# A change to a kernel

A Trainium2 kernel in raw Bass. Each change is traced through the code before it is run; then its result is given, and at the end why.

## The inputs

From the reference program:

~~~python
kernel_name = 'mk_metaformer_d1_conv_nchw512_r4_ecfa96'
~~~

The reference program's inputs, by name, type and shape:

~~~text
x: float32 [4, 128, 16, 16]
L0_conv_norm_g: float32 [128]
L0_conv_norm_b: float32 [128]
L0_conv_in_proj_w: float32 [128, 32]
L0_conv_conv_w: float32 [64, 4]
L0_conv_conv_b: float32 [64]
L0_conv_x_proj_w: float32 [34, 64]
L0_conv_dt_proj_w: float32 [64, 2]
L0_conv_dt_proj_b: float32 [64]
L0_conv_A_log: float32 [64, 16]
L0_conv_D_param: float32 [64]
L0_conv_out_proj_w: float32 [32, 64]
L0_conv_proj_w: float32 [128, 128]
L0_conv_proj_b: float32 [128]
L0_conv_skip_scale: float32 [1]
L0_ffn_router_w: float32 [16, 128]
L0_ffn_gate_w: float32 [16, 128, 256]
L0_ffn_up_w: float32 [16, 128, 256]
L0_ffn_down_w: float32 [16, 256, 128]
~~~

## The kernel

This version passes the check below. Parts that the changes do not touch are left out, as marked.

~~~python
from contextlib import ExitStack
import numpy as np
import concourse.bass as bass
from concourse import mybir
P = 128
BATCH, C, T = 4, 128, 256
CHUNKS, DM, DI = 4, 32, 64
PAIRS = CHUNKS // 2
NS = 16
RANK = 2
TAPS = 4
E, F = 16, 256
FH = F // P
HALVES = 2
N = BATCH * T // HALVES
GROUPS = HALVES * PAIRS
DTK = 2 * RANK + 1
LN2 = float(np.log(2.0))
LOG1P = (2.00000001, 0.66666317, 0.40024839, 0.27961494, 0.28174741)
BLK = N // P
EPS_IN, EPS = 1e-6, 1e-5
WCH = 2
CHUNKS_W = 2 * E // WCH
SCAN0, SCAN1 = 0, PAIRS * NS
STEPS = GROUPS * NS
POOL0 = 3 * NS
POOL_SLOTS = 20
STAGES = 6
ACT_ROUNDS = 6
PIECES = 9
F32, F32R, U32 = mybir.dt.float32, mybir.dt.float32r, mybir.dt.uint32
ALU, ACT = mybir.AluOpType, mybir.ActivationFunctionType
COLS = {}
_at = 0
for _name, _width in (("norm_g", 1), ("norm_b", 1), ("proj_b", 1), ("skip", 1), ("conv_w", TAPS), ("conv_b", 1),
                      ("D", 1), ("A_log", NS), ("in_x", P), ("in_z", P), ("bc", P), ("dt_in", 2 * RANK),
                      ("dt_out", P), ("out", 2 * DM), ("proj", P), ("router", E)):
    COLS[_name] = (_at, _at + _width)
    _at += _width
NPACK = _at
def build(nc, x, params, gate_w, up_w, down_w, out):
    with ExitStack() as ctx:
        def sb(name, shape, dt=F32):
            return ctx.enter_context(nc.sbuf_tensor(name, shape, dt))
        bank = [ctx.enter_context(nc.psum_tensor(f"bank{i}", [P, N], F32)) for i in range(8)]
        STATE_SUM = (7, 6, 7)
        BACK = ((4, 5), (2, 3))
        YSUM, SPREAD = 6, 7
        GATE, UP = (4, 0), (5, 1)
        def b_bank(k):
            return (2, 1)[k % 2] if k < POOL0 else 2
        def c_bank(k):
            return (3, 0)[k % 2] if k < POOL0 else 3
        def dt_bank(gr):
            return 3 + gr if gr else 0
        def before(bank_of, k):
            return max((j + 1 for j in range(k) if bank_of(j) == bank_of(k)), default=0)
        X = sb("X", [P, HALVES, N])
        par = sb("par", [P, NPACK])
        W_hi = [sb("Wg_hi", [P, E, F], F32R), sb("Wu_hi", [P, E, F], F32R)]
        W_lo = [sb("Wg_lo", [P, E, F], F32R), sb("Wu_lo", [P, E, F], F32R)]
        Wd = sb("Wd", [P, E, FH, C])
        mean_w = sb("mean_w", [P, P])
        var_in_w = sb("var_in_w", [P, P])
# ... lines 65 to 70 left out
        A = sb("A", [P, NS])
        xm = sb("xm", [P, HALVES, N])
        sq = sb("sq", [P, HALVES, N])
        chk = sb("chk", [P, HALVES, N])
        xc = sb("xc", [P, GROUPS, N])
        zs = sb("zs", [P, GROUPS, N])
        dt = sb("dt", [P, GROUPS, N])
        dtx = sb("dtx", [P, GROUPS, N])
        BC = sb("BC", [P, GROUPS, N], F32R)
        y = sb("y", [P, GROUPS, N])
        ring = sb("ring", [P, 3 + 3 + 2 + 3 + 2, N])
        u, Bs, h, hc, dA = ring[:, 0:3], ring[:, 3:6], ring[:, 6:8], ring[:, 8:11], ring[:, 11:13]
        L = sb("L", [P, BLK, E])
# ... lines 84 to 90 left out
        CE = sb("CE", [P // 2, HALVES, N], F32R)
# ... lines 92 to 95 left out
        xs = xc[:, 0, :]
        th = dt[:, 0:FH]
        hid = (y[:, 0:FH], zs[:, 0:FH])
        tn = xm
        dtr = ring[0:DTK, 5:5 + GROUPS]
        lr = y
        lw = dtx
        stages = [ring[:, 9 + i] for i in range(4)] + [sq[:, hb] for hb in range(HALVES)]
        def stage(c):
            return stages[c % STAGES].rearrange("p (e f) -> p e f", f=F)
        eps_in, eps, zero, mln2, rest_row = (cst[:, i:i + 1] for i in range(5))
        def p(name):
            a, b = COLS[name]
            return par[:, a:b]
        names = ("x_in0 x_in1 par_in wd_in const0 const1 ident_r sel0 sel1 sel_r sele_r A_r cen_r sq_r mean_r var_r ln_r "
                 "rstd_r norm_r chk_r xi_r z_r conv_r xc_r zs_r bc_r dtraw_r dtr_r dtp_r bch_r bcl_r abs_r lz_r lw_r "
                 "lq_r lp_r dt_r dtx_r pB pC Bs_r dA_r u_r scan_r hc_r red_r acc_r yg_r y_r op_r y2_r y3_r "
                 "pj_r x1_r tn_r tnh_r tnl_r lg_r L_r top_r topi_r topf_r dif_r ex_r sum_r w0_r w1_r eq_r ow_r ce_r "
                 "tr_r ceh_r cel_r ceb_r xs_r xsh_r xsl_r g_r up_r th_r m_r hid_r yd_r res_r out_d "
                 "w_hi w_hi2 w_lo rest0").split() + [f"w_in{c}" for c in range(CHUNKS_W)]
        S = {n: ctx.enter_context(nc.semaphore(n)) for n in names}
        def acc_count(k):
            return sum(1 for i in range(POOL0, k) if i % NS)
        def beside(slot):
            steps = [i for i in range(POOL_SLOTS) if i % 5 != 4]
            if slot in steps:
                return POOL0 + steps.index(slot)
            return STEPS if slot == POOL_SLOTS else None
        def back_pieces(e):
            first = POOL_SLOTS // FH + 1
            i, room = e - first, E - first
            return range(PIECES * i // room, PIECES * (i + 1) // room) if i >= 0 else ()
        block = ctx.enter_context(nc.Block())
        @block.sync
        def _(sp):
            for hb in range(HALVES):
                sp.dma_start(X[:, hb, :].rearrange("p (b t) -> p b t", t=T),
                             x[2 * hb:2 * hb + 2].rearrange("b c t -> c b t")).then_inc(S[f"x_in{hb}"], 16)
            for c in range(CHUNKS_W):
                if c >= STAGES:
                    sp.wait_ge(S["w_lo"], c - STAGES + 1)
                elif c >= STAGES - HALVES:
                    sp.wait_ge(S["norm_r"], c - (STAGES - HALVES) + 1)
                src = (gate_w, up_w)[c * WCH // E][c * WCH % E:c * WCH % E + WCH]
                sp.dma_start(stage(c), src.rearrange("e h f -> h e f"))\
                    .then_inc(S[f"w_in{c}"], 16)
                if c == 5:
                    sp.dma_start(Wd[:], down_w.rearrange("e (f p) h -> p e f h", p=P)).then_inc(S["wd_in"], 16)
            for hb in range(HALVES):
                sp.wait_ge(S["res_r"], hb + 1)
                sp.dma_start(out[2 * hb:2 * hb + 2].rearrange("b c t -> c b t"),
                             X[:, hb, :].rearrange("p (b t) -> p b t", t=T)).then_inc(S["out_d"], 16)
            sp.wait_ge(S["out_d"], 16 * HALVES)
        @block.gpsimd
        def _(pool):
# ... lines 151 to 156 left out
            for row in (32, 96):
                pool.wait_ge(S["rest0"], 1 + row // 96)
                g.memset(cst[row:row + 32, 4:5], -1.0).then_inc(S["rest0"], 1)
            pool.wait_ge(S["rest0"], 3)
            g.memset(unit[:], 0.0).then_inc(S["sel0"], 1)
            pool.wait_ge(S["sel0"], 1)
            for q in range(4):
                v = unit[32 * q:32 * q + 32, :]
                g.affine_select(out=v, in_=v, compare_op=ALU.not_equal, fill=1.0, base=0,
                                pattern=[[-1, 32]], channel_multiplier=1).then_inc(S["sel1"], 1)
            pool.wait_ge(S["sel1"], 4)
            g.memset(dtr, 1.0).then_inc(S["const1"], 1)
            g.memset(cpad[:], 0.0).then_inc(S["const1"], 1)
            g.iota(iota_e[:], pattern=[[0, BLK], [1, E]], base=0, channel_multiplier=0,
                   allow_small_or_imprecise_dtypes=True).then_inc(S["const1"], 1)
            g.memset(ident[:], 0.0).then_inc(S["sel0"], 1)
            pool.wait_ge(S["sel0"], 2)
            g.affine_select(out=ident[:], in_=ident[:], compare_op=ALU.not_equal, fill=1.0, base=0,
                            pattern=[[-1, P]], channel_multiplier=1).then_inc(S["ident_r"], 1)
            def split_rest(c):
                if c < ACT_ROUNDS:
                    pool.wait_ge(S["w_hi"], c + 1)
                else:
                    pool.wait_ge(S["w_hi2"], c - ACT_ROUNDS + 1)
                w, es = c * WCH // E, slice(c * WCH % E, c * WCH % E + WCH)
                g.tensor_tensor(W_lo[w][:, es], stage(c),
                                W_hi[w][:, es].bitcast(F32), ALU.subtract).then_inc(S["w_lo"], 1)
            for c in range(CHUNKS_W - 4):
                split_rest(c)
            def scan_source(gr):
                pool.wait_ge(S["dt_r"], gr + 1)
                g.tensor_tensor(dtx[:, gr, :], dt[:, gr, :], xc[:, gr, :], ALU.mult).then_inc(S["dtx_r"], 1)
            def scan_input(k):
                pool.wait_ge(S["Bs_r"], k + 1)
                if k >= 3:
                    pool.wait_ge(S["scan_r"], 2 * (k - 2))
                g.tensor_tensor(u[:, k % 3], dtx[:, k // NS, :], Bs[:, k % 3], ALU.mult).then_inc(S["u_r"], 1)
            def add_state(k):
                if k > POOL0:
                    pool.wait_ge(S["hc_r"], k + 1)
                    pool.wait_ge(S["acc_r"], acc_count(k))
                    g.tensor_tensor(y[:, k // NS, :], y[:, k // NS, :], hc[:, k % 3], ALU.add).then_inc(S["acc_r"], 1)
            def split_scaled(k):
                pool.wait_ge(S["xsh_r"], k + 1)
                if k >= 2:
                    pool.wait_ge(S["up_r"], FH * (k - 1))
                g.tensor_tensor(xs_lo[:, k % 2, :], xs, xs_hi[:, k % 2, :].bitcast(F32), ALU.subtract)\
                    .then_inc(S["xsl_r"], 1)
            scan_source(0)
            for c in range(CHUNKS_W - 4, CHUNKS_W):
                split_rest(c)
            for k in range(SCAN0, POOL0):
                if k % NS == 0:
                    pool.wait_ge(S["dtx_r"], k // NS + 1)
                scan_input(k)
                if k % 6 == 5 and k // 6 + 1 < GROUPS:
                    scan_source(k // 6 + 1)
            pool.wait_ge(S["dtx_r"], GROUPS)
            scan_input(POOL0)
            split_scaled(0)
            for slot in range(FH * E):
                k = beside(slot)
                if k is not None:
                    if k + 1 < STEPS:
                        scan_input(k + 1)
                    add_state(k - 1)
                if slot % FH == 0 and slot // FH + 1 < E:
                    split_scaled(slot // FH + 1)
            for e in range(E):
                split_scaled(E + e)
        @block.scalar
        def _(act):
            a = nc.scalar
            act.dma_start(par[:], params).then_inc(S["par_in"], 16)
            a.preload_act_table_set("natural_log_exp_and_others")
            act.wait_ge(S["par_in"], 16)
            act.wait_ge(S["const0"], 6)
            a.activation(A[:], p("A_log"), ACT.Exp, bias=zero).then_inc(S["A_r"], 1)
            def square(hb, n):
                act.wait_ge(S["cen_r"], n + 1)
                a.activation(sq[:, hb, :], xm[:, hb, :], ACT.Square, bias=zero).then_inc(S["sq_r"], 1)
            def inverse_std(hb, n, b, bias):
                act.wait_ge(S["var_r"], n + 1)
                a.activation(sq[:, hb, :], bank[b][:], ACT.Ln, bias=bias).then_inc(S["ln_r"], 1)
                act.wait_ge(S["ln_r"], n + 1)
                a.activation(sq[:, hb, :], sq[:, hb, :], ACT.Exp, scale=-0.5, bias=zero).then_inc(S["rstd_r"], 1)
            def round_weights(c):
                act.wait_ge(S[f"w_in{c}"], 16)
                w, es = c * WCH // E, slice(c * WCH % E, c * WCH % E + WCH)
                a.activation(W_hi[w][:, es], stage(c), ACT.Copy)\
                    .then_inc(S["w_hi"], 1)
            for hb in range(HALVES):
                square(hb, hb)
            for hb in range(HALVES):
                inverse_std(hb, hb, 2 + hb, eps_in)
            a.preload_act_table_set("silu_and_others")
            def copy_rank(gr):
                act.wait_ge(S["dtraw_r"], gr + 1)
                a.activation(dtr[0:2 * RANK, gr, :], bank[gr][0:2 * RANK, :], ACT.Copy).then_inc(S["dtr_r"], 1)
            def round_bc(gr):
                act.wait_ge(S["bc_r"], gr + 1)
                a.activation(BC[:, gr, :], bank[4 + gr][:], ACT.Copy).then_inc(S["bch_r"], 1)
            def softplus_terms(gr):
                act.wait_ge(S["dtp_r"], gr + 1)
                a.activation(dt[:, gr, :], bank[dt_bank(gr)][:], ACT.Abs, bias=zero).then_inc(S["abs_r"], 1)
                act.wait_ge(S["abs_r"], gr + 1)
                a.activation(dt[:, gr, :], dt[:, gr, :], ACT.Sigmoid, scale=-1.0, bias=mln2).then_inc(S["lz_r"], 1)
                act.wait_ge(S["lz_r"], gr + 1)
                a.activation(lw[:, gr, :], dt[:, gr, :], ACT.Square, bias=zero).then_inc(S["lw_r"], 1)
            def gate_z(gr):
                act.wait_ge(S["z_r"], gr + 1)
                a.activation(zs[:, gr, :], bank[gr][:], ACT.Silu, bias=zero).then_inc(S["zs_r"], 1)
            def convolved(gr):
                hb, q = divmod(gr, PAIRS)
                act.wait_ge(S["conv_r"], TAPS * PAIRS * hb + (TAPS - 1) * PAIRS + q + 1)
                a.activation(xc[:, gr, :], y[:, gr, :], ACT.Silu, bias=p("conv_b")).then_inc(S["xc_r"], 1)
# ... lines 273 to 286 left out
            for gr in (2, 3):
                convolved(gr)
            a.preload_act_table_set("sigmoid_and_others")
            softplus_terms(0)
            for gr in (2, 3):
                copy_rank(gr)
                round_bc(gr)
            for gr in range(1, GROUPS):
                softplus_terms(gr)
            a.preload_act_table_set("natural_log_exp_and_others")
            def copy_b(k):
                act.wait_ge(S["pB"], k + 1)
                if k >= 3:
                    act.wait_ge(S["u_r"], k - 2)
                a.activation(Bs[:, k % 3], bank[b_bank(k)][:], ACT.Copy).then_inc(S["Bs_r"], 1)
            def decay(k):
                if k >= 2:
                    act.wait_ge(S["scan_r"], 2 * (k - 1))
                s = k % NS
                a.activation(dA[:, k % 2], dt[:, k // NS, :], ACT.Exp, scale=A[:, s:s + 1], bias=zero)\
                    .then_inc(S["dA_r"], 1)
            def scan_step(k):
                if k + 3 < STEPS:
                    copy_b(k + 3)
                if k + 2 < STEPS:
                    decay(k + 2)
            act.wait_ge(S["A_r"], 2)
            act.wait_ge(S["w_lo"], CHUNKS_W)
            act.wait_ge(S["dt_r"], 1)
            for k in range(3):
                copy_b(k)
            for k in range(2):
                decay(k)
            for k in range(SCAN0, SCAN1):
                if (k + 2) % NS == 0:
                    act.wait_ge(S["dt_r"], (k + 2) // NS + 1)
                scan_step(k)
            def back(hb, i):
                bk = BACK[hb]
                if i == 2:
                    square(hb, HALVES + 2 * hb)
                if i in (3, 6):
                    a.preload_act_table_set("natural_log_exp_and_others")
                if i == 3:
                    inverse_std(hb, HALVES + 2 * hb, bk[0], eps)
                if i == 5:
                    square(hb, HALVES + 2 * hb + 1)
                if i == 6:
                    inverse_std(hb, HALVES + 2 * hb + 1, bk[1], eps)
                    act.wait_ge(S["tn_r"], hb + 1)
                    a.activation(tn_hi[:, hb, :], tn[:, hb, :], ACT.Copy).then_inc(S["tnh_r"], 1)
                if i == 7:
                    act.wait_ge(S["dif_r"], hb + 1)
                    a.activation(e1[:], e1[:], ACT.Exp, bias=zero).then_inc(S["ex_r"], 1)
                if i == 8:
                    act.wait_ge(S["tr_r"], BLK * (hb + 1))
                    a.activation(CE[:, hb, :], bank[bk[1]][0:64, :], ACT.Copy).then_inc(S["ceh_r"], 1)
            def round_scaled(k):
                act.wait_ge(S["xs_r"], k + 1)
                if k >= 2:
                    act.wait_ge(S["up_r"], FH * (k - 1))
                a.activation(xs_hi[:, k % 2, :], xs, ACT.Copy).then_inc(S["xsh_r"], 1)
            def gate_tanh(k, f):
                act.wait_ge(S["g_r"], FH * k + f + 1)
                if k:
                    act.wait_ge(S["hid_r"], FH * (k - 1) + f + 1)
                a.activation(th[:, f, :], bank[GATE[f]][:], ACT.Tanh, scale=0.5, bias=zero).then_inc(S["th_r"], 1)
            for k in range(SCAN1, POOL0):
                scan_step(k)
                if k % 2:
                    back(0, (k - SCAN1) // 2)
            back(0, PIECES - 1)
            a.preload_act_table_set("exp_and_others")
            round_scaled(0)
            for k in range(HALVES * E):
                for f in range(FH):
                    gate_tanh(k, f)
                    j = beside(FH * k + f)
                    if j is not None and j < STEPS:
                        scan_step(j)
                    if f == 0 and k + 1 < HALVES * E and k != E - 1:
                        round_scaled(k + 1)
                if k < E:
                    for i in back_pieces(k):
                        back(1, i)
                if k == E - 1:
                    round_scaled(E)
        @block.vector
        def _(dve):
            v = nc.vector
            def centre(hb, n, b, src):
                dve.wait_ge(S["mean_r"], n + 1)
                v.tensor_tensor(xm[:, hb, :], src, bank[b][:], ALU.subtract).then_inc(S["cen_r"], 1)
            def scale(hb, n, name="norm_r"):
                dve.wait_ge(S["rstd_r"], n + 1)
                v.tensor_tensor(xm[:, hb, :], xm[:, hb, :], sq[:, hb, :], ALU.mult).then_inc(S[name], 1)
# ... lines 383 to 385 left out
            v.tensor_copy(sel[:].rearrange("r s (j d) -> r s j d", j=2),
                          unit[:].rearrange("r (j s o) -> r s j o", j=2, o=1).broadcast_to([P, NS, 2, DI]))\
                .then_inc(S["sel_r"], 1)
            v.tensor_scalar(sel_e[:], unit[0:64, 0:E], 0.5, None, ALU.mult).then_inc(S["sele_r"], 1)
            dve.wait_ge(S["A_r"], 1)
            v.tensor_scalar(A[:], A[:], -1.0, None, ALU.mult).then_inc(S["A_r"], 1)
            for hb in range(HALVES):
                scale(hb, hb)
# ... lines 394 to 399 left out
            for hb in range(HALVES):
                for tap in range(TAPS):
                    for gr in range(PAIRS * hb, PAIRS * (hb + 1)):
# ... lines 403 to 405 left out
                        if tap == 0:
                            dve.wait_ge(S["xi_r"], gr + 1)
                            v.tensor_scalar(dst, src, w, None, ALU.mult).then_inc(S["conv_r"], 1)
                        else:
                            dve.wait_ge(S["conv_r"], (TAPS * hb + tap - 1) * PAIRS + gr % PAIRS + 1)
                            v.scalar_tensor_tensor(dst, src, w, dst, ALU.mult, ALU.add).then_inc(S["conv_r"], 1)
            def bc_rest(gr):
                dve.wait_ge(S["bch_r"], gr + 1)
                v.scalar_tensor_tensor(BC[:, gr, :], BC[:, gr, :].bitcast(F32), rest_row, bank[4 + gr][:],
                                       ALU.mult, ALU.add).then_inc(S["bcl_r"], 1)
            def softplus(gr, i):
                if i == 0:
                    dve.wait_ge(S["lw_r"], gr + 1)
                    v.tensor_scalar(lr[:, gr, :], lw[:, gr, :], LOG1P[4], LOG1P[3], ALU.mult, ALU.add)\
                        .then_inc(S["lq_r"], 1)
                elif i < 4:
                    dve.wait_ge(S["lq_r"], 4 * gr + i)
                    v.scalar_tensor_tensor(lr[:, gr, :], lr[:, gr, :], 0.0 if i == 1 else LOG1P[4 - i], lw[:, gr, :],
                                           ALU.add, ALU.mult).then_inc(S["lq_r"], 1)
                elif i == 4:
                    dve.wait_ge(S["lq_r"], 4 * gr + 4)
                    v.scalar_tensor_tensor(lr[:, gr, :], lr[:, gr, :], LOG1P[0], dt[:, gr, :], ALU.add, ALU.mult)\
                        .then_inc(S["lp_r"], 1)
                else:
                    dve.wait_ge(S["lp_r"], gr + 1)
                    v.scalar_tensor_tensor(dt[:, gr, :], bank[dt_bank(gr)][:], 0.0, lr[:, gr, :], ALU.max, ALU.add)\
                        .then_inc(S["dt_r"], 1)
            dve.wait_ge(S["rest0"], 3)
            def round_weights(c):
                dve.wait_ge(S[f"w_in{c}"], 16)
                w, es = c * WCH // E, slice(c * WCH % E, c * WCH % E + WCH)
                v.tensor_copy(W_hi[w][:, es], stage(c)).then_inc(S["w_hi2"], 1)
# ... lines 438 to 450 left out
            def scan(k):
                dve.wait_ge(S["dA_r"], k + 1)
                dve.wait_ge(S["u_r"], k + 1)
                if k >= 2:
                    dve.wait_ge(S["hc_r"], k - 1)
                for b in range(2):
                    t = slice(b * T, (b + 1) * T)
                    v.tensor_tensor_scan(h[:, k % 2, t], dA[:, k % 2, t], u[:, k % 3, t], 0.0,
                                         ALU.mult, ALU.add).then_inc(S["scan_r"], 1)
            def weigh(k):
                dve.wait_ge(S["pC"], k + 1)
                dve.wait_ge(S["scan_r"], 2 * (k + 1))
                if k >= 3:
                    dve.wait_ge(S["red_r"], min(k - 2, POOL0))
                if k - 3 > POOL0:
                    dve.wait_ge(S["acc_r"], acc_count(k - 2))
                dst = y[:, k // NS, :] if k == POOL0 else hc[:, k % 3]
                v.tensor_tensor(dst, h[:, k % 2], bank[c_bank(k)][:], ALU.mult).then_inc(S["hc_r"], 1)
            def finish_group(gr):
                if gr < GROUPS - 1:
                    dve.wait_ge(S["red_r"], NS * (gr + 1))
                    total = bank[STATE_SUM[gr]][:]
                else:
                    dve.wait_ge(S["acc_r"], acc_count(STEPS))
                    total = y[:, gr, :]
                v.scalar_tensor_tensor(y[:, gr, :], xc[:, gr, :], p("D"), total, ALU.mult, ALU.add)\
                    .then_inc(S["yg_r"], 1)
                dve.wait_ge(S["yg_r"], gr + 1)
                v.tensor_tensor(y[:, gr, :], y[:, gr, :], zs[:, gr, :], ALU.mult).then_inc(S["y_r"], 1)
            def back(hb, i):
                bk = BACK[hb]
                if i == 0:
                    finish_group(PAIRS * hb + 1)
                if i == 1:
                    dve.wait_ge(S["op_r"], hb + 1)
                    v.scalar_tensor_tensor(chk[:, hb, :], chk[:, hb, :], p("skip"), bank[bk[0]][:], ALU.mult, ALU.add)\
                        .then_inc(S["y2_r"], 1)
                if i == 2:
                    centre(hb, HALVES + 2 * hb, bk[1], chk[:, hb, :])
                if i == 3:
                    scale(hb, HALVES + 2 * hb)
                    dve.wait_ge(S["norm_r"], HALVES + hb + 1)
                    v.tensor_scalar(chk[:, hb, :], xm[:, hb, :], p("norm_g"), p("norm_b"), ALU.mult, ALU.add)\
                        .then_inc(S["y3_r"], 1)
                if i == 4:
                    dve.wait_ge(S["pj_r"], hb + 1)
                    v.scalar_tensor_tensor(X[:, hb, :], bank[bk[1]][:], p("proj_b"), X[:, hb, :], ALU.add, ALU.add)\
                        .then_inc(S["x1_r"], 1)
                if i == 5:
                    centre(hb, HALVES + 2 * hb + 1, bk[0], X[:, hb, :])
                if i == 6:
                    scale(hb, HALVES + 2 * hb + 1, "tn_r")
                    dve.wait_ge(S["tnh_r"], hb + 1)
                    v.tensor_tensor(tn_lo[:, hb, :], tn[:, hb, :], tn_hi[:, hb, :].bitcast(F32), ALU.subtract)\
                        .then_inc(S["tnl_r"], 1)
                if i == 7:
                    dve.wait_ge(S["lg_r"], hb + 1)
                    v.tensor_copy(L[:].rearrange("p b e -> p (b e)"), bank[bk[0]][:, 0:BLK * E]).then_inc(S["L_r"], 1)
                    dve.wait_ge(S["L_r"], hb + 1)
                    for b in range(BLK):
                        v.max(top[:, b, :], L[:, b, :]).then_inc(S["top_r"], 1)
                    for b in range(BLK):
                        dve.wait_ge(S["top_r"], BLK * hb + b + 1)
                        v.max_index(topi[:, b, :], top[:, b, :], L[:, b, :]).then_inc(S["topi_r"], 1)
                    v.tensor_tensor(e1[:], top[:, :, 1:2], top[:, :, 0:1], ALU.subtract).then_inc(S["dif_r"], 1)
                    dve.wait_ge(S["topi_r"], BLK * (hb + 1))
                    v.tensor_copy(topf[:], topi[:, :, 0:2]).then_inc(S["topf_r"], 1)
                if i == 8:
                    dve.wait_ge(S["topf_r"], hb + 1)
                    for j in range(2):
                        v.tensor_tensor(oh[:, j], iota_e[:], topf[:, :, j:j + 1].broadcast_to([P, BLK, E]),
                                        ALU.is_equal).then_inc(S["eq_r"], 1)
                    dve.wait_ge(S["ex_r"], hb + 1)
                    v.tensor_scalar(w01[:, :, 0:1], e1[:], 1.0, None, ALU.add).then_inc(S["sum_r"], 1)
                    dve.wait_ge(S["sum_r"], hb + 1)
                    v.reciprocal(w01[:, :, 0:1], w01[:, :, 0:1]).then_inc(S["w0_r"], 1)
                    dve.wait_ge(S["w0_r"], hb + 1)
                    v.tensor_tensor(w01[:, :, 1:2], e1[:], w01[:, :, 0:1], ALU.mult).then_inc(S["w1_r"], 1)
                    dve.wait_ge(S["w1_r"], hb + 1)
                    for j in range(2):
                        dve.wait_ge(S["eq_r"], 2 * hb + j + 1)
                        v.tensor_tensor(oh[:, j], oh[:, j], w01[:, :, j:j + 1].broadcast_to([P, BLK, E]), ALU.mult)\
                            .then_inc(S["ow_r"], 1)
                    dve.wait_ge(S["ow_r"], 2 * hb + 2)
                    for part in range(2):
                        v.tensor_tensor(cpad[:, :, 32 * part:32 * part + E], oh[:, 0], oh[:, 1], ALU.add)\
                            .then_inc(S["ce_r"], 1)
                    dve.wait_ge(S["ceh_r"], hb + 1)
                    v.tensor_tensor(CE[32:64, hb, :], bank[bk[1]][32:64, :], CE[32:64, hb, :].bitcast(F32),
                                    ALU.subtract).then_inc(S["cel_r"], 1)
            def scale_tokens(k):
                dve.wait_ge(S["ceb_r"], k + 1)
                if k:
                    dve.wait_ge(S["xsl_r"], k)
                v.tensor_tensor(xs, tn[:, k // E, :], bank[SPREAD][:], ALU.mult).then_inc(S["xs_r"], 1)
            def gate(k, f):
                dve.wait_ge(S["th_r"], FH * k + f + 1)
                v.scalar_tensor_tensor(th[:, f, :], th[:, f, :], 1.0, bank[GATE[f]][:], ALU.add, ALU.mult)\
                    .then_inc(S["m_r"], 1)
            def hidden(k, f):
                dve.wait_ge(S["up_r"], FH * k + f + 1)
                dve.wait_ge(S["m_r"], FH * k + f + 1)
                if k >= 2:
                    dve.wait_ge(S["yd_r"], FH * (k - 2) + f + 1)
                v.tensor_tensor(hid[k % 2][:, f, :], th[:, f, :], bank[UP[f]][:], ALU.mult).then_inc(S["hid_r"], 1)
            for k in range(SCAN0, SCAN1):
                scan(k)
                if k:
                    weigh(k - 1)
                if k // 6 + 1 < GROUPS:
                    softplus(k // 6 + 1, k % 6)
                if k == NS + 3:
                    finish_group(0)
            for k in range(SCAN1, POOL0):
                scan(k)
                weigh(k - 1)
                if k % 2:
                    back(0, (k - SCAN1) // 2)
            weigh(POOL0 - 1)
            back(0, PIECES - 1)
            finish_group(2)
            scale_tokens(0)
            for k in range(HALVES * E):
                for f in range(FH):
                    gate(k, f)
                    j = beside(FH * k + f)
                    if j is not None and j < STEPS:
                        scan(j)
                    hidden(k, f)
                    if j is not None and j > POOL0:
                        weigh(j - 1)
                    if f == 0 and k + 1 < HALVES * E and k != E - 1:
                        scale_tokens(k + 1)
                if k < E:
                    for i in back_pieces(k):
                        back(1, i)
                if k % E == E - 1:
                    if k == E - 1:
                        scale_tokens(E)
                    hb = k // E
                    dve.wait_ge(S["yd_r"], (k + 1) * FH)
                    v.tensor_tensor(X[:, hb, :], X[:, hb, :], bank[YSUM][:], ALU.add).then_inc(S["res_r"], 1)
        @block.tensor
        def _(pe):
            t = nc.tensor
            pe.wait_ge(S["const0"], 2)
            def mm(o, w, r, name, start=True, stop=True):
                return t.matmul(o, w, r, start=start, stop=stop).then_inc(S[name], 1)
            def mean(b, src):
                mm(bank[b][:], mean_w[:], src, "mean_r")
            def variance(hb, n, b, w):
                pe.wait_ge(S["sq_r"], n + 1)
                mm(bank[b][:], w[:], sq[:, hb, :], "var_r")
            def keep_warm(count):
                for _ in range(count):
                    t.matmul(bank[7][:, 0:P], mean_w[:], mean_w[:], start=True, stop=True)
# ... lines 607 to 625 left out
            def project_dt(gr):
                pe.wait_ge(S["dtr_r"], gr + 1)
                if gr:
                    pe.wait_ge(S["bcl_r"], gr)
                mm(bank[dt_bank(gr)][:], p("dt_out")[0:DTK], dtr[:, gr, :], "dtp_r")
# ... lines 631 to 635 left out
                    mm(bank[4 + gr][:], p("bc"), xc[:, gr, :], "bc_r")
                for gr in range(PAIRS * hb, PAIRS * (hb + 1)):
                    project_dt(gr)
            pe.wait_ge(S["sel_r"], 1)
            pe.wait_ge(S["ident_r"], 1)
            pe.wait_ge(S["bcl_r"], GROUPS)
            keep_warm(16)
            pe.wait_ge(S["dt_r"], 1)
            def sum_state(k):
                gr, s = divmod(k, NS)
                if k == 2 * NS:
                    pe.wait_ge(S["yg_r"], 2)
                elif k == NS:
                    pe.wait_ge(S["dt_r"], GROUPS)
                pe.wait_ge(S["hc_r"], k + 1)
                mm(bank[STATE_SUM[gr]][:], ident[:], hc[:, k % 3], "red_r", s == 0, s == NS - 1)
            def spread_b(k):
                if before(b_bank, k):
                    pe.wait_ge(S["Bs_r"], before(b_bank, k))
                mm(bank[b_bank(k)][:], sel[0:64, k % NS, :], BC[0:64, k // NS, :], "pB")
            def spread_c(k):
                if before(c_bank, k):
                    pe.wait_ge(S["hc_r"], before(c_bank, k))
                mm(bank[c_bank(k)][:], sel[64:128, k % NS, :], BC[64:128, k // NS, :], "pC")
            for k in range(3):
                spread_b(k)
            spread_c(0)
            keep_warm(8)
            for k in range(SCAN0, SCAN1):
                spread_b(k + 3)
                if k + 1 < SCAN1:
                    spread_c(k + 1)
                if k >= 2:
                    sum_state(k - 2)
            def back(hb, i):
                bk = BACK[hb]
                if i == 1:
                    for q in range(PAIRS):
                        pe.wait_ge(S["y_r"], 2 * hb + q + 1)
                        o = t.matmul(bank[bk[0]][64 * q:64 * q + 64, :], p("out"), y[:, 2 * hb + q, :],
                                     start=True, stop=True)
                    o.then_inc(S["op_r"], 1)
                if i == 2:
                    pe.wait_ge(S["y2_r"], hb + 1)
                    mean(bk[1], chk[:, hb, :])
                if i == 3:
                    variance(hb, HALVES + 2 * hb, bk[0], mean_w)
                if i == 4:
                    pe.wait_ge(S["y3_r"], hb + 1)
                    mm(bank[bk[1]][:], p("proj"), chk[:, hb, :], "pj_r")
                if i == 5:
                    pe.wait_ge(S["x1_r"], hb + 1)
                    mean(bk[0], X[:, hb, :])
                if i == 6:
                    variance(hb, HALVES + 2 * hb + 1, bk[1], mean_w)
                if i == 7:
                    pe.wait_ge(S["tn_r"], hb + 1)
                    for b in range(BLK):
                        o = t.matmul(bank[bk[0]][:, b * E:(b + 1) * E], tn[:, hb, b * P:(b + 1) * P], p("router"),
                                     start=True, stop=True)
                    o.then_inc(S["lg_r"], 1)
                if i == 8:
                    pe.wait_ge(S["ce_r"], 2 * (hb + 1))
                    for b in range(BLK):
                        t.transpose(bank[bk[1]][0:64, b * P:(b + 1) * P], cpad[:, b, :], ident[:])\
                            .then_inc(S["tr_r"], 1)
            def spread_gate(k):
                pe.wait_ge(S["cel_r"], k // E + 1)
                if k:
                    pe.wait_ge(S["xs_r"], k)
                mm(bank[SPREAD][:], sel_e[:, k % E:k % E + 1].broadcast_to([P // 2, P]), CE[:, k // E, :], "ceb_r")
            def product(b, w, k, f, hi, lo, name):
                ws = slice(f * P, (f + 1) * P)
                t.matmul(bank[b][:], W_hi[w][:, k % E, ws], hi, start=True, stop=False)
                t.matmul(bank[b][:], W_hi[w][:, k % E, ws], lo, start=False, stop=False)
                mm(bank[b][:], W_lo[w][:, k % E, ws], hi, name, False, True)
            def down(k, f):
                pe.wait_ge(S["hid_r"], FH * k + f + 1)
                e = k % E
                if e == 0 and f == 0 and k:
                    pe.wait_ge(S["res_r"], k // E)
                mm(bank[YSUM][:], Wd[:, e, f, :], hid[k % 2][:, f, :], "yd_r",
                   e == 0 and f == 0, e == E - 1 and f == FH - 1)
            for k in range(SCAN1, POOL0):
                spread_b(k + 3)
                sum_state(k - 2)
                spread_c(k)
                if k % 2:
                    back(0, (k - SCAN1) // 2)
            sum_state(POOL0 - 2)
            sum_state(POOL0 - 1)
            back(0, PIECES - 1)
            pe.wait_ge(S["sele_r"], 1)
            pe.wait_ge(S["wd_in"], 16)
            pe.wait_ge(S["w_lo"], CHUNKS_W)
            pe.wait_ge(S["yg_r"], 3)
            spread_gate(0)
            for k in range(HALVES * E):
                hb = k // E
                for f in range(FH):
                    slot = FH * k + f
                    if f == 0:
                        pe.wait_ge(S["tnl_r"], hb + 1)
                    if slot >= FH:
                        pe.wait_ge(S["m_r"], slot - 1)
                    product(GATE[f], 0, k, f, tn_hi[:, hb, :], tn_lo[:, hb, :], "g_r")
                    j = beside(slot)
                    if j is not None:
                        if j + 3 < STEPS:
                            spread_b(j + 3)
                        if j > POOL0:
                            spread_c(j - 1)
                    if f == 0:
                        pe.wait_ge(S["xsl_r"], k + 1)
                    if slot >= FH:
                        pe.wait_ge(S["hid_r"], slot - 1)
                    product(UP[f], 1, k, f, xs_hi[:, k % 2, :], xs_lo[:, k % 2, :], "up_r")
                    if f == 0 and k + 1 < HALVES * E and k != E - 1:
                        spread_gate(k + 1)
                    if k % E:
                        down(k - 1, f)
                if k < E:
                    for i in back_pieces(k):
                        back(1, i)
                if k % E == E - 1:
                    if k == E - 1:
                        spread_gate(E)
                    for f in range(FH):
                        down(k, f)
def kernel(**inputs):
    import concourse.bacc as bacc
    from concourse.bass_utils import run_bass_kernel_spmd as run
    a = {k.removeprefix("L0_"): np.asarray(v) for k, v in inputs.items()}
    par = np.zeros((P, NPACK), np.float32)
    def put(name, m, row=0, col=0):
        c0 = COLS[name][0] + col
        par[row:row + m.shape[0], c0:c0 + m.shape[1]] = m
    put("norm_g", a["conv_norm_g"][:, None])
    put("norm_b", a["conv_norm_b"][:, None])
    put("proj_b", a["conv_proj_b"][:, None])
    put("skip", np.broadcast_to(a["conv_skip_scale"][:, None], (P, 1)))
    put("proj", a["conv_proj_w"].T)
    put("router", a["ffn_router_w"].T)
    for j in range(2):
        for name, key in (("conv_b", "conv_conv_b"), ("D", "conv_D_param")):
            put(name, a[key][:, None], DI * j)
        put("conv_w", a["conv_conv_w"], DI * j)
        put("A_log", a["conv_A_log"], DI * j)
        put("dt_in", a["conv_x_proj_w"].T[:, 0:RANK], DI * j, RANK * j)
        put("dt_out", a["conv_dt_proj_w"].T, RANK * j, DI * j)
        put("dt_out", a["conv_dt_proj_b"][None, :], 2 * RANK, DI * j)
        put("out", a["conv_out_proj_w"].T, DI * j, DM * j)
        for part in range(2):
# ... lines 789 to 796 left out
    args = [nc.dram_tensor(k, v.shape, F32, kind="ExternalInput").ap() for k, v in arrays.items()]
    out = nc.dram_tensor("out", (BATCH, C, T), F32, kind="ExternalOutput").ap()
    build(nc, *args, out)
    r = run(nc, [arrays], core_ids=[0])
    return r.results[0]["out"].reshape(BATCH, C, 16, 16)
~~~

## The check

Each version is built for the chip and then run in the instruction-level simulator with its race detector on. The run must end, and the outputs must be finite and agree with the reference within bounds. A version can fail by a data race, a semaphore race, a deadlock, NaN or inf, wrong values, a read of memory that it has not written, or a refusal by the build. The simulator fills memory that was never written with NaN and refuses most reads of bytes that still belong to an earlier tile. The race detector takes semaphore waits and drains, with what follows from them, as order. Queue order serves between TensorE's matmuls and transposes, except in the row-tile case below; on another engine it does not order a compute instruction's write after an earlier compute instruction's read, whatever the distance. It also counts as data races, when nothing orders them, two engines on one PSUM bank and 32-partition quadrant, reads included; two matmuls from different row tiles of one tiling mode into one bank and quadrant; and two Pool instructions in which different Q7 cores both read or both write the same 16 partitions, the cores being counted from each operand's start partition. A wait on an engine's compute instruction covers its earlier compute instructions. Most reads of SBUF or PSUM bytes last written under another tensor's name are refused, padding included.

## Change 1, to the kernel above

~~~diff
--- before.py
+++ after.py
@@ -24,10 +24,12 @@
 SCAN0, SCAN1 = 0, PAIRS * NS
 STEPS = GROUPS * NS
 POOL0 = 3 * NS
-POOL_SLOTS = 20
+LEAD_END = POOL0 + 2
+SCAN_SLOTS = 18
 STAGES = 6
 ACT_ROUNDS = 6
-PIECES = 9
+BACK_STEP = SCAN1 + 1
+ITEMS = 13
 F32, F32R, U32 = mybir.dt.float32, mybir.dt.float32r, mybir.dt.uint32
 ALU, ACT = mybir.AluOpType, mybir.ActivationFunctionType
 COLS = {}
@@ -48,9 +50,9 @@
         YSUM, SPREAD = 6, 7
         GATE, UP = (4, 0), (5, 1)
         def b_bank(k):
-            return (2, 1)[k % 2] if k < POOL0 else 2
+            return (2, 1)[k % 2] if k < LEAD_END else 2
         def c_bank(k):
-            return (3, 0)[k % 2] if k < POOL0 else 3
+            return (3, 0)[k % 2] if k < LEAD_END else 3
         def dt_bank(gr):
             return 3 + gr if gr else 0
         def before(bank_of, k):
@@ -116,15 +118,13 @@
         S = {n: ctx.enter_context(nc.semaphore(n)) for n in names}
         def acc_count(k):
             return sum(1 for i in range(POOL0, k) if i % NS)
+        step_at = {t * SCAN_SLOTS // (STEPS - LEAD_END): LEAD_END + t for t in range(STEPS - LEAD_END)}
+        step_at[SCAN_SLOTS] = STEPS
         def beside(slot):
-            steps = [i for i in range(POOL_SLOTS) if i % 5 != 4]
-            if slot in steps:
-                return POOL0 + steps.index(slot)
-            return STEPS if slot == POOL_SLOTS else None
-        def back_pieces(e):
-            first = POOL_SLOTS // FH + 1
-            i, room = e - first, E - first
-            return range(PIECES * i // room, PIECES * (i + 1) // room) if i >= 0 else ()
+            return step_at.get(slot)
+        def back_item(slot):
+            i = slot - SCAN_SLOTS - 1
+            return i if i in range(ITEMS) and slot < FH * E else None
         block = ctx.enter_context(nc.Block())
         @block.sync
         def _(sp):
@@ -205,14 +205,13 @@
             scan_source(0)
             for c in range(CHUNKS_W - 4, CHUNKS_W):
                 split_rest(c)
-            for k in range(SCAN0, POOL0):
+            for k in range(SCAN0, LEAD_END + 1):
                 if k % NS == 0:
                     pool.wait_ge(S["dtx_r"], k // NS + 1)
                 scan_input(k)
-                if k % 6 == 5 and k // 6 + 1 < GROUPS:
-                    scan_source(k // 6 + 1)
-            pool.wait_ge(S["dtx_r"], GROUPS)
-            scan_input(POOL0)
+                if k % 6 == 2 and k // 6 in range(1, GROUPS):
+                    scan_source(k // 6)
+                add_state(k - 2)
             split_scaled(0)
             for slot in range(FH * E):
                 k = beside(slot)
@@ -323,22 +322,25 @@
                 scan_step(k)
             def back(hb, i):
                 bk = BACK[hb]
-                if i == 2:
+                if i == 3:
                     square(hb, HALVES + 2 * hb)
-                if i in (3, 6):
+                if i in (4, 8) and hb:
                     a.preload_act_table_set("natural_log_exp_and_others")
-                if i == 3:
+                if i == 4:
                     inverse_std(hb, HALVES + 2 * hb, bk[0], eps)
-                if i == 5:
+                if i == 7:
                     square(hb, HALVES + 2 * hb + 1)
-                if i == 6:
+                if i == 8:
                     inverse_std(hb, HALVES + 2 * hb + 1, bk[1], eps)
+                if i in (4, 8) and hb:
+                    a.preload_act_table_set("exp_and_others")
+                if i == 9:
                     act.wait_ge(S["tn_r"], hb + 1)
                     a.activation(tn_hi[:, hb, :], tn[:, hb, :], ACT.Copy).then_inc(S["tnh_r"], 1)
-                if i == 7:
+                if i == 10:
                     act.wait_ge(S["dif_r"], hb + 1)
                     a.activation(e1[:], e1[:], ACT.Exp, bias=zero).then_inc(S["ex_r"], 1)
-                if i == 8:
+                if i == 12:
                     act.wait_ge(S["tr_r"], BLK * (hb + 1))
                     a.activation(CE[:, hb, :], bank[bk[1]][0:64, :], ACT.Copy).then_inc(S["ceh_r"], 1)
             def round_scaled(k):
@@ -351,11 +353,9 @@
                 if k:
                     act.wait_ge(S["hid_r"], FH * (k - 1) + f + 1)
                 a.activation(th[:, f, :], bank[GATE[f]][:], ACT.Tanh, scale=0.5, bias=zero).then_inc(S["th_r"], 1)
-            for k in range(SCAN1, POOL0):
+            for k in range(SCAN1, LEAD_END):
+                back(0, k - BACK_STEP)
                 scan_step(k)
-                if k % 2:
-                    back(0, (k - SCAN1) // 2)
-            back(0, PIECES - 1)
             a.preload_act_table_set("exp_and_others")
             round_scaled(0)
             for k in range(HALVES * E):
@@ -364,11 +364,9 @@
                     j = beside(FH * k + f)
                     if j is not None and j < STEPS:
                         scan_step(j)
+                    back(1, back_item(FH * k + f))
                     if f == 0 and k + 1 < HALVES * E and k != E - 1:
                         round_scaled(k + 1)
-                if k < E:
-                    for i in back_pieces(k):
-                        back(1, i)
                 if k == E - 1:
                     round_scaled(E)
         @block.vector
@@ -487,23 +485,24 @@
                         .then_inc(S["y2_r"], 1)
                 if i == 2:
                     centre(hb, HALVES + 2 * hb, bk[1], chk[:, hb, :])
-                if i == 3:
+                if i == 4:
                     scale(hb, HALVES + 2 * hb)
                     dve.wait_ge(S["norm_r"], HALVES + hb + 1)
                     v.tensor_scalar(chk[:, hb, :], xm[:, hb, :], p("norm_g"), p("norm_b"), ALU.mult, ALU.add)\
                         .then_inc(S["y3_r"], 1)
-                if i == 4:
+                if i == 5:
                     dve.wait_ge(S["pj_r"], hb + 1)
                     v.scalar_tensor_tensor(X[:, hb, :], bank[bk[1]][:], p("proj_b"), X[:, hb, :], ALU.add, ALU.add)\
                         .then_inc(S["x1_r"], 1)
-                if i == 5:
+                if i == 6:
                     centre(hb, HALVES + 2 * hb + 1, bk[0], X[:, hb, :])
-                if i == 6:
+                if i == 8:
                     scale(hb, HALVES + 2 * hb + 1, "tn_r")
+                if i == 9:
                     dve.wait_ge(S["tnh_r"], hb + 1)
                     v.tensor_tensor(tn_lo[:, hb, :], tn[:, hb, :], tn_hi[:, hb, :].bitcast(F32), ALU.subtract)\
                         .then_inc(S["tnl_r"], 1)
-                if i == 7:
+                if i == 9:
                     dve.wait_ge(S["lg_r"], hb + 1)
                     v.tensor_copy(L[:].rearrange("p b e -> p (b e)"), bank[bk[0]][:, 0:BLK * E]).then_inc(S["L_r"], 1)
                     dve.wait_ge(S["L_r"], hb + 1)
@@ -515,7 +514,7 @@
                     v.tensor_tensor(e1[:], top[:, :, 1:2], top[:, :, 0:1], ALU.subtract).then_inc(S["dif_r"], 1)
                     dve.wait_ge(S["topi_r"], BLK * (hb + 1))
                     v.tensor_copy(topf[:], topi[:, :, 0:2]).then_inc(S["topf_r"], 1)
-                if i == 8:
+                if i == 10:
                     dve.wait_ge(S["topf_r"], hb + 1)
                     for j in range(2):
                         v.tensor_tensor(oh[:, j], iota_e[:], topf[:, :, j:j + 1].broadcast_to([P, BLK, E]),
@@ -535,6 +534,7 @@
                     for part in range(2):
                         v.tensor_tensor(cpad[:, :, 32 * part:32 * part + E], oh[:, 0], oh[:, 1], ALU.add)\
                             .then_inc(S["ce_r"], 1)
+                if i == 12:
                     dve.wait_ge(S["ceh_r"], hb + 1)
                     v.tensor_tensor(CE[32:64, hb, :], bank[bk[1]][32:64, :], CE[32:64, hb, :].bitcast(F32),
                                     ALU.subtract).then_inc(S["cel_r"], 1)
@@ -561,13 +561,11 @@
                     softplus(k // 6 + 1, k % 6)
                 if k == NS + 3:
                     finish_group(0)
-            for k in range(SCAN1, POOL0):
+            for k in range(SCAN1, LEAD_END):
                 scan(k)
                 weigh(k - 1)
-                if k % 2:
-                    back(0, (k - SCAN1) // 2)
-            weigh(POOL0 - 1)
-            back(0, PIECES - 1)
+                back(0, k - BACK_STEP)
+            weigh(LEAD_END - 1)
             finish_group(2)
             scale_tokens(0)
             for k in range(HALVES * E):
@@ -577,13 +575,11 @@
                     if j is not None and j < STEPS:
                         scan(j)
                     hidden(k, f)
-                    if j is not None and j > POOL0:
+                    if j is not None and j > LEAD_END:
                         weigh(j - 1)
                     if f == 0 and k + 1 < HALVES * E and k != E - 1:
                         scale_tokens(k + 1)
-                if k < E:
-                    for i in back_pieces(k):
-                        back(1, i)
+                    back(1, back_item(FH * k + f))
                 if k % E == E - 1:
                     if k == E - 1:
                         scale_tokens(E)
@@ -644,7 +640,7 @@
             def sum_state(k):
                 gr, s = divmod(k, NS)
                 if k == 2 * NS:
-                    pe.wait_ge(S["yg_r"], 2)
+                    pe.wait_ge(S["yg_r"], 1)
                 elif k == NS:
                     pe.wait_ge(S["dt_r"], GROUPS)
                 pe.wait_ge(S["hc_r"], k + 1)
@@ -680,21 +676,21 @@
                     mean(bk[1], chk[:, hb, :])
                 if i == 3:
                     variance(hb, HALVES + 2 * hb, bk[0], mean_w)
-                if i == 4:
+                if i == 5:
                     pe.wait_ge(S["y3_r"], hb + 1)
                     mm(bank[bk[1]][:], p("proj"), chk[:, hb, :], "pj_r")
-                if i == 5:
+                if i == 6:
                     pe.wait_ge(S["x1_r"], hb + 1)
                     mean(bk[0], X[:, hb, :])
-                if i == 6:
+                if i == 7:
                     variance(hb, HALVES + 2 * hb + 1, bk[1], mean_w)
-                if i == 7:
+                if i == 9:
                     pe.wait_ge(S["tn_r"], hb + 1)
                     for b in range(BLK):
                         o = t.matmul(bank[bk[0]][:, b * E:(b + 1) * E], tn[:, hb, b * P:(b + 1) * P], p("router"),
                                      start=True, stop=True)
                     o.then_inc(S["lg_r"], 1)
-                if i == 8:
+                if i == 11:
                     pe.wait_ge(S["ce_r"], 2 * (hb + 1))
                     for b in range(BLK):
                         t.transpose(bank[bk[1]][0:64, b * P:(b + 1) * P], cpad[:, b, :], ident[:])\
@@ -716,19 +712,23 @@
                     pe.wait_ge(S["res_r"], k // E)
                 mm(bank[YSUM][:], Wd[:, e, f, :], hid[k % 2][:, f, :], "yd_r",
                    e == 0 and f == 0, e == E - 1 and f == FH - 1)
-            for k in range(SCAN1, POOL0):
+            for k in range(SCAN1, LEAD_END):
+                if k - BACK_STEP not in (3, 7):
+                    back(0, k - BACK_STEP)
                 spread_b(k + 3)
-                sum_state(k - 2)
                 spread_c(k)
-                if k % 2:
-                    back(0, (k - SCAN1) // 2)
-            sum_state(POOL0 - 2)
-            sum_state(POOL0 - 1)
-            back(0, PIECES - 1)
+                if k - 2 < POOL0:
+                    sum_state(k - 2)
+                if k - BACK_STEP in (3, 7):
+                    back(0, k - BACK_STEP)
+            for k in range(LEAD_END - 2, POOL0):
+                sum_state(k)
             pe.wait_ge(S["sele_r"], 1)
             pe.wait_ge(S["wd_in"], 16)
             pe.wait_ge(S["w_lo"], CHUNKS_W)
             pe.wait_ge(S["yg_r"], 3)
+            pe.wait_ge(S["Bs_r"], LEAD_END)
+            pe.wait_ge(S["hc_r"], LEAD_END)
             spread_gate(0)
             for k in range(HALVES * E):
                 hb = k // E
@@ -743,7 +743,7 @@
                     if j is not None:
                         if j + 3 < STEPS:
                             spread_b(j + 3)
-                        if j > POOL0:
+                        if j > LEAD_END:
                             spread_c(j - 1)
                     if f == 0:
                         pe.wait_ge(S["xsl_r"], k + 1)
@@ -754,9 +754,7 @@
                         spread_gate(k + 1)
                     if k % E:
                         down(k - 1, f)
-                if k < E:
-                    for i in back_pieces(k):
-                        back(1, i)
+                    back(1, back_item(slot))
                 if k % E == E - 1:
                     if k == E - 1:
                         spread_gate(E)
~~~

### Trace

1. Diff, hunk by hunk.
 - Constants: `LEAD_END` = 50, `SCAN_SLOTS` = 18, `BACK_STEP` = 33, `ITEMS` = 13. `POOL_SLOTS` and `PIECES` go.
 - `b_bank`/`c_bank`: alternation now runs to step 49 (banks 2/1 and 3/0).
 - `beside` and `back_item` replace the slot tables.
 - Pool: lead loop is 0..50, `scan_source` moves, `add_state(k - 2)` is added, `pool.wait_ge(S["dtx_r"], GROUPS)` goes.
 - Scalar: `back` renumbered over 0..12, preloads only for hb=1, back before `scan_step` in the lead.
 - Vector: same renumbering, lead to 49, `weigh` for j > 50.
 - PE: `yg_r` wait 2 becomes 1, renumbering, reordered lead, new waits `Bs_r` 50 and `hc_r` 50.

2. Tables. t*18//14 for t = 0..13 gives 0,1,2,3,5,6,7,9,10,11,12,14,15,16: fourteen distinct keys for steps 50..63, and slot 18 maps to 64. `back_item` gives 0..12 at slots 19..31, otherwise None. `back(1, None)` matches no branch on any engine. Lead calls carry -1..16; only k = 33..45 do work. Each item runs exactly once per half.

3. Pool sources. `k % 6 == 2` gives k = 8, 14, 20 for groups 1, 2, 3. They wait `dt_r` 2, 3, 4, which Vector raises at k = 5, 11, 17. Does each come before its reader? `scan_input(16)`, (32), (48) sit behind `dtx_r` 2, 3, 4 at `k % NS == 0`; 48 is inside range(0, 51), so the removed wait has its replacement. `lw` shares dtx, but `dt_r` follows the last `lw` read. Vector at k=17 needs only u(17), which Pool makes before k=20, so there is no cycle.

4. `add_state` in the lead reaches 48 at most, and `k > POOL0` makes all of them empty. Slot 0 has k=50: `scan_input(51)`, `add_state(49)` with `hc_r` 50 and acc_count(49)=0. Slot 18 does `add_state(63)`. All fifteen, 49..63, run once, and `finish_group(3)` waits 15.

5. hc reuse. `weigh(49)` writes hc[1], whose last user is 46: `red_r` 47. `weigh(50)`: user 47, `red_r` 48. `weigh(51)`: slot 0 was last used by 45, because 48 went to y. `weigh(52)`: acc_count(50)=1 covers `add_state(49)`. `weigh(48)` writes y[:,3] earlier than before; the earlier Vector accesses of it as `lr` are covered by its own wait `scan_r` 98, as a wait on an engine's compute instruction covers its earlier compute instructions.

6. Banks of the lead. `spread_b(50)` into bank 2 waits `Bs_r` 49 (last user 48); 51 waits `Bs_r` 51; 52 waits `Bs_r` 52. At PE k=49 that needs `copy_b(51)` in Scalar's step 48, which needs u(48), which needs scan(45). None depends on PE k=49. `spread_c(49)` into bank 0 waits `hc_r` 48; `spread_c(50)` into bank 3 waits 49.

7. Handover to FFN. `product` writes banks 4, 0, 5, 1. Could bank 0 still be read by `weigh(49)` or bank 1 by `copy_b(49)`? PE waits `hc_r` 50 and `Bs_r` 50 first; exactly those instructions meet them. Banks 4 and 5 were last read for L and CE; `spread_gate(0)` waits `cel_r` 1, which follows both. The Trainium skill's PSUM page asks for guarding by bank × quadrant, and these waits do so.

8. The weakened wait. `sum_state(32)` starts bank 7 again; its last reader is `finish_group(0)`, whose `yg_r` is 1. Group 1 lives in bank 6, next written by `down` after `yg_r` 3. So 1 suffices.

9. Sums. PE k=32..49 gives `sum_state(30..47)`; the trailing range(48, 48) is empty. `finish_group(2)` waits `red_r` 48, met by `sum_state(47)` at k=49, which needs `weigh(47)` from Vector k=48. It closes.

10. Lead back, first half, by hand.
 - k=33: Vector waits `red_r` 32; PE k=33 issues `sum_state(31)` after `spread_c(33)` (`hc_r` 32, from Vector k=32).
 - k=34: PE opens with y_r 1, 2 and writes bank 4; Vector takes `op_r` 1.
 - k=35: PE waits `y2_r` 1, mean into 5; Vector centres on `mean_r` 3.
 - k=36: Scalar squares on `cen_r` 3; PE variance comes at the end on `sq_r` 3, into bank 4, whose reader was finished before `cen_r` 3.
 - k=37: Scalar Ln on `var_r` 3; Vector scales on `rstd_r` 3.

 Scalar's back now stands before `scan_step(k)`. Does Vector's scan(k) need it? dA(k) was made in Scalar step k-2, and `weigh(k-1)` needs `spread_c(k-1)` from PE k-1. No cycle.

11. Second half of the lead.
 - k=38: bank 5 on `y3_r`; k=39: bank 4 mean on `x1_r`, which follows the Ln read.
 - k=40: square and then variance into bank 5. k=41: Ln, Vector makes `tn_r` 1.
 - k=42: Scalar tn_hi, PE logits in bank 4, Vector waits `tnh_r`, `lg_r`. k=43: Exp on `dif_r`, Vector `ce_r` 2.
 - k=44: PE transposes to bank 5, `tr_r` 4 with BLK=4. k=45: Scalar CE copy, Vector low part.

 Each wait names something issued in the previous trip, or earlier in the same trip with no return edge.

12. Group-1 back in FFN. BACK[1] is banks 2 and 3. PE item 1 at slot 20 waits `y_r` 3 and then, before its second matmul, `y_r` 4, which follows weigh(63), hence the last reads of banks 2 and 3; its first write into bank 2 is behind the slot's wait for `m_r` 19, which follows scan(63) and so, through u(63), `Bs_r` 64. Slot 22: PE variance needs `sq_r` 5 from Scalar slot 22, fed by Vector slot 21. Slot 27: Ln on `var_r` 6 from PE slot 26. Slot 28: `tnh_r`, `lg_r` 2. Slot 30: transposes. Slot 31: Scalar `tr_r` 8, Vector `ceh_r` 2. Then `spread_gate(16)` needs `cel_r` 2, and Vector calls `scale_tokens(16)` after its item 12. Order holds.

13. FFN steps. Slot 0: PE `spread_b(53)` waits `Bs_r` 53 from Scalar's step 49 (u_r 50, in Pool's lead). Scalar `copy_b(53)` needs u(50), which Pool issued before `split_scaled(0)`. Slot 1: scan(51) uses u(51) from Pool slot 0; `weigh(50)` uses `spread_c(50)` from PE slot 1, placed before the UP product that `hidden` wants. Slot 2: `spread_c(51)` waits `hc_r` 51 from Vector slot 1. Middle, slot 9 (step 57): copy_b(60) needs u(57), made at slot 7. Slot 18: `spread_c(63)`, `weigh(63)`. Nothing circular.

14. Tables. For hb=0 natural_log_exp is already preloaded and serves Ln and Exp. For hb=1 it is loaded before each Ln/Exp pair, and exp_and_others after serves Tanh and Exp. Square at item 7 now runs under exp_and_others; the earlier version's i == 2 square already ran beside Tanh. The skill says the compiler back end places a load before an activation that needs one.

15. Omitted lines: definitions of tn_hi, tn_lo, xs_hi, xs_lo and parts of Vector and PE setup are not shown, so further aliases are not judged. Repeated e1, oh, w01, cpad and L writes at hb=1 each follow own-engine or chained waits (`topf_r`, `lg_r`, `ceh_r`).

16. Weighing. No fault was found. The riskiest new access is the first FFN write into banks 0 and 1 right after the longer alternation; `pe.wait_ge(S["hc_r"], LEAD_END)` and `pe.wait_ge(S["Bs_r"], LEAD_END)` close it. Forecast: this version should pass, with residual risk in unprinted aliases.

Verdict before the run: it passes the check (chance of passing: 88 in 100).

### Result

The version passed the check.

## Why change 1 passed

A near version deadlocked:

~~~text
DeadlockException: Deadlock detected!
simulate(): machine quiescent with 27 timeline(s) still parked — deadlock:
  Core 0: PE waits for DVE, DVE waits for PE.
  Core 0: PE is stuck at I-2850 (Matmult, kernel.py:670): y_r (Sem148) is 1 and must be >= 2. DVE I-1658 (TensorTensor, kernel.py:476) would add 1, but comes 1 instruction after I-1656, where DVE is stuck; 2 more instructions would add to it.
  Core 0: DVE is stuck at I-1656 (TensorScalarPtr, kernel
~~~

From that version to this one:

~~~diff
--- before.py
+++ after.py
@@ -29,4 +29,5 @@
 STAGES = 6
 ACT_ROUNDS = 6
+BACK_STEP = SCAN1 + 1
 ITEMS = 13
 F32, F32R, U32 = mybir.dt.float32, mybir.dt.float32r, mybir.dt.uint32
@@ -354,5 +355,5 @@
                 a.activation(th[:, f, :], bank[GATE[f]][:], ACT.Tanh, scale=0.5, bias=zero).then_inc(S["th_r"], 1)
             for k in range(SCAN1, LEAD_END):
-                back(0, k - SCAN1)
+                back(0, k - BACK_STEP)
                 scan_step(k)
             a.preload_act_table_set("exp_and_others")
@@ -564,5 +565,5 @@
                 scan(k)
                 weigh(k - 1)
-                back(0, k - SCAN1)
+                back(0, k - BACK_STEP)
             weigh(LEAD_END - 1)
             finish_group(2)
@@ -713,12 +714,12 @@
                    e == 0 and f == 0, e == E - 1 and f == FH - 1)
             for k in range(SCAN1, LEAD_END):
-                if k - SCAN1 not in (3, 7):
-                    back(0, k - SCAN1)
+                if k - BACK_STEP not in (3, 7):
+                    back(0, k - BACK_STEP)
                 spread_b(k + 3)
                 spread_c(k)
                 if k - 2 < POOL0:
                     sum_state(k - 2)
-                if k - SCAN1 in (3, 7):
-                    back(0, k - SCAN1)
+                if k - BACK_STEP in (3, 7):
+                    back(0, k - BACK_STEP)
             for k in range(LEAD_END - 2, POOL0):
                 sum_state(k)
~~~

The fragile place is the first trips of the lead loop, where Vector's item 0 and PE's item 1 meet around `sum_state(31)`. `finish_group(1)` waits `red_r` 32, and PE raises that with `sum_state(31)`, which it issues in trip k = 33 after `spread_c(33)`. PE's item 1 waits `y_r` 2, which `finish_group(1)` raises.

With `BACK_STEP = SCAN1 + 1`, Vector runs item 0 at k = 33 and PE runs item 1 at the opening of k = 34. `sum_state(31)` is then already ahead of that wait.

The near version used `k - SCAN1`. PE's item 1 opened k = 33, with only `sum_state(30)` behind it, so `red_r` could reach 31. Its message shows PE stuck on `y_r` at 1, needing 2, and DVE stuck at I-1656, just before the instruction that would add to it. I-1656 is likely the first operation of `finish_group(1)`, waiting for `red_r` 32; the printed message breaks off before naming that semaphore.

The rule comes from the code and the message: each engine takes its stream in order, so an increment placed behind a blocked wait never comes. In the kernel before the change, `sum_state(k - 2)` stood before `back` in each PE trip, and item 1 came only at k = 35.

The trace in hindsight. Step 10 decided it: it places `sum_state(31)` in PE's k = 33, Vector's `red_r` 32 wait in the same trip and PE's `y_r` waits at k = 34. That is the margin which the near version lacked. Step 16 names the handover of banks 0 and 1 as the riskiest access; its two waits do close that, though the near version's run broke at the item offset.



The pass settles, for the simulator, the doubt in step 15 about aliases in left-out lines. Step 14 leans on the back end placing table loads; the result does not settle that for a chip.

To carry over. When pieces of a chain are moved to the head of a trip on one engine, check that every increment which the partner engine needs before it can answer is issued in an earlier trip, not later in the same one. Count the first trips of each engine side by side.
